# A change to a kernel

A Trainium2 kernel in raw Bass. Each change is traced through the code before it is run; then its result is given, and at the end why.

## The inputs

The reference program's inputs, by name, type and shape:

~~~text
x: float32 [1, 256, 256]
ctx_1024: float32 [1, 4096, 256]
mask_BxS2_bf1: bool [1, 4096]
L0_xattn_ln_x_g: float32 [256]
L0_xattn_ln_x_b: float32 [256]
L0_xattn_ln_l_g: float32 [256]
L0_xattn_ln_l_b: float32 [256]
L0_xattn_qn_g: float32 [64]
L0_xattn_kn_g: float32 [64]
L0_xattn_Wq: float32 [256, 1024]
L0_xattn_Wkv: float32 [256, 2048]
L0_xattn_Wout: float32 [1024, 256]
L0_xattn_bout: float32 [256]
L0_attn_Wq: float32 [256, 256]
L0_attn_bq: float32 [256]
L0_attn_Wk: float32 [256, 256]
L0_attn_bk: float32 [256]
L0_attn_Wv: float32 [256, 256]
L0_attn_bv: float32 [256]
L0_attn_Wo: float32 [256, 256]
L0_attn_bo: float32 [256]
L0_attn_Wfc: float32 [256, 256]
L0_attn_bfc: float32 [256]
L0_attn_proj: float32 [44, 16]
L0_ffn_Wg: float32 [256, 8]
L0_ffn_W1: float32 [8, 256, 1024]
L0_ffn_b1: float32 [8, 1024]
L0_ffn_W2: float32 [8, 1024, 256]
L0_ffn_b2: float32 [8, 256]
L0_ffn_Ws1: float32 [256, 1024]
L0_ffn_bs1: float32 [1024]
L0_ffn_Ws2: float32 [1024, 256]
L0_ffn_bs2: float32 [256]
~~~

## The kernel

This version passes the check below. Parts that the changes do not touch are left out, as marked.

~~~python
from contextlib import ExitStack
import concourse.bass as bass
from concourse import mybir
ALU = mybir.AluOpType
ACT = mybir.ActivationFunctionType
AX_X = mybir.AxisListType.X
F32 = mybir.dt.float32
F32R = mybir.dt.float32r
U32 = mybir.dt.uint32
P = 128
D = 256
KD = D // P
NQ = 256
QT = NQ // P
NCTX = 4096
CT = NCTX // P
NT = CT + QT
H = 16
DH = 64
INNER = H * DH
HQ = 4
NQUAD = H // HQ
QW = HQ * DH
NTILES = NQUAD * NT
GT = 4
# ... lines 26 to 36 left out
F = 1024
FT = F // P
SHARED = 0.1
# ... lines 40 to 58 stand in the diff
        with eng.Fori(0, turns) as i:
            for c in range(per):
                body(Turn(first + c, per, i))
        first += turns * per
    for c in range(first, end):
        body(Turn(c, per))
class PerformerWeights:
    def __init__(self, hold, sem):
        self.w = {name: hold(name, [P, KD, D]) for name in ("Wq", "Wk", "Wv", "Wo", "Wfc")}
        self.columns = {name: hold(name, [P, KD]) for name in ("bq", "bk", "bo")}
        self.spread = {name: hold(name, [P, D]) for name in ("bv", "bfc")}
        self.proj_bd = hold("proj_bd", [P, H // KD, M])
        self.diag_bd = hold("diag_bd", [P, H // KD])
        self.pair_mask = hold("pair_mask", [PAIR, 2, VW])
        self.w_in, self.bias_in, self.proj_in = sem("f_w_in"), sem("f_bias_in"), sem("f_proj_in")
        self.blocks_zeroed, self.blocks_started = sem("f_blocks_zeroed"), sem("f_blocks_started")
        self.blocks_half, self.blocks_done = sem("f_blocks_half"), sem("f_blocks_done")
class ExpertWeights:
    def __init__(self, stay, sem):
        self.w1_raw = [stay(f"w1_raw{b}", [P, KD, F]) for b in range(2)]
        self.w2_raw = [stay(f"w2_raw{b}", [P, FT, D]) for b in range(2)]
        self.b1 = stay("b1", [P, E + 1, FT])
        self.w1_first = stay("w1_first", [P, KD, 2, F], F32R)
        self.w2_first = stay("w2_first", [P, FT, 2, D], F32R)
        self.w1_in, self.w2_in = [sem(f"w1_in{b}") for b in range(2)], [sem(f"w2_in{b}") for b in range(2)]
        self.b1_in = sem("b1_in")
        self.w1_hi, self.w1_lo, self.w2_hi, self.w2_lo = sem("w1_hi"), sem("w1_lo"), sem("w2_hi"), sem("w2_lo")
def perceiver_kernel(nc, a, out, only_attention=False):
    xn_dram = nc.dram_tensor("xn_parts", (NT, P, KD * 2 * P), F32).ap()
    with ExitStack() as outer:
        def sem(name):
            return outer.enter_context(nc.semaphore(name))
        def keep(name, shape, dt=F32):
            return outer.enter_context(nc.sbuf_tensor(name, shape, dt))
# ... lines 93 to 96 left out
        with ExitStack() as scope:
            def stay(name, shape, dt=F32):
                return scope.enter_context(nc.sbuf_tensor(name, shape, dt))
            attn_out = stay("attn_out", [P, NQUAD, HQ * NQ])
            weight_sum = stay("weight_sum", [P, NQUAD, HQ * NQ])
            wout = stay("wout", [P, H, 2, D], F32R)
            bout = stay("bout", [P, D])
            bout_in = sem("bout_in")
            with ExitStack() as inner:
                def hold(name, shape, dt=F32):
                    return inner.enter_context(nc.sbuf_tensor(name, shape, dt))
                wkv = hold("wkv", [P, NQUAD, KD, 2, 2 * QW], F32R)
                q_parts = hold("q_parts", [P, H, 2, NQ], F32R)
# ... lines 110 to 119 stand in the diff
                    return inner.enter_context(nc.sbuf_tensor("f_" + name, shape, dt))
                fw = PerformerWeights(hold, sem)
                attention_output(nc, sem, a, x_res, ident, attn_out, weight_sum, wout, bout, bout_in, fw, ew)
                if not only_attention:
                    performer(nc, sem, x_res, ident, neg_half, fw, ew)
            if not only_attention:
# ... lines 126 to 132 stand in the diff
        def sb(name, shape, dt=F32):
            return ctx.enter_context(nc.sbuf_tensor("p_" + name, shape, dt))
        def ring(n, name, shape, dt=F32):
            return [sb(f"{name}{b}", shape, dt) for b in range(n)]
        rows = ring(3, "rows", [P, GT, D])
        stats = ring(2, "stats", [P, GT, 6])
# ... lines 139 to 144 stand in the diff
        u = ring(2, "u", [P, KD, GT, P])
        latent_parts = sb("latent_parts", [P, QT, KD, 2, P], F32R)
# ... lines 147 to 153 stand in the diff
        gqk = sb("gqk", [P, DH])
        gq_col = sb("gq_col", [P, 2])
        gqk_col = sb("gqk_col", [P, 1])
        bound = sb("bound", [P, DH + 2])
        mask_raw = sb("mask_raw", [P, CT], mybir.dt.uint8)
        mask_f = sb("mask_f", [P, CT])
        q_ss, q_ms, q_rms = sb("q_ss", [P, QT, H]), sb("q_ms", [P, QT, H]), sb("q_rms", [P, QT, H])
        qn = attn_out[:].rearrange("p q n -> p (q n)").rearrange("p (j h c d) -> p j h c d", j=QT, h=H, c=2)
        zt_ps = [ctx.enter_context(nc.psum_tensor(f"p_zt_ps{b}", [P, KD, GT * P], F32)) for b in range(2)]
        q_ps = ctx.enter_context(nc.psum_tensor("p_q_ps", [P, QT, INNER], F32))
        x_in, gains_in, gq_in, mask_in, wq_in = sem("x_in"), sem("gains_in"), sem("gq_in"), sem("mask_in"), sem("wq_in")
        rows_in, w_in = [sem(f"rows_in{b}") for b in range(3)], [sem(f"w_in{b}") for b in range(2)]
# ... lines 166 to 178 stand in the diff
            return QT if n == 0 else GT
        block = ctx.enter_context(nc.Block())
        @block.sync
        def _(sp):
            sp.dma_start(x_res[:], a["x"].rearrange("o (j p) d -> p (o j) d", p=P)).then_inc(x_in, 16)
            sp.dma_start(rows[1][:], ctx_rows[0]).then_inc(rows_in[1], 16)
            sp.dma_start(rows[2][:], ctx_rows[1]).then_inc(rows_in[2], 16)
            sp.dma_start(rows[0][:], ctx_rows[2]).then_inc(rows_in[0], 16)
# ... lines 187 to 193 stand in the diff
                             parts_of(n)[:, 0:t].bitcast(F32).rearrange("p t k s n -> p t (k s n)")).then_inc(parts_out[n % 2], 16)
            sp.wait_ge(parts_out[0], 16 * (groups // 2))
            sp.wait_ge(parts_out[1], 16 * (groups // 2))
        @block.gpsimd
        def _(pool):
# ... lines 199 to 207 left out
            def root(n):
                t = tiles_of(n)
                pool.wait_ge(eps_done, n + 1)
                nc.gpsimd.tensor_tensor(rstd[n % 2][:, 0:t], var_eps[n % 2][:, 0:t], neg_half[:, 0:t], ALU.pow).then_inc(root_done, 1)
            def weights_lo(quad):
                pool.wait_ge(w_hi, quad + 1)
                nc.gpsimd.tensor_tensor(wkv[:, quad, :, 1, :], w_raw[quad % 2][:], wkv[:, quad, :, 0, :].bitcast(F32),
                                        ALU.subtract).then_inc(w_lo, 1)
# ... lines 216 to 223 stand in the diff
            queries_root(0)
            root(5)
            queries_root(1)
            root(6)
            root(7)
            root(8)
            weights_lo(2)
            pool.wait_ge(wq_lo, 1)
# ... lines 232 to 235 left out
        def _(act):
            act.dma_start(wq_raw, a["L0_xattn_Wq"].rearrange("(k p) n -> p k n", p=P)).then_inc(wq_in, 16)
            with nc.allow_non_contiguous_dma(reason="a vector onto partitions"):
                for n, name in enumerate(("ln_l_g", "ln_l_b", "ln_x_g", "ln_x_b")):
                    act.dma_start(gains[:, n // 2, n % 2, :], a["L0_xattn_" + name].rearrange("(k p) -> p k", p=P)).then_inc(gains_in, 16)
                for n, name in enumerate(("qn_g", "kn_g")):
                    act.dma_start(gq[:, n, :], a["L0_xattn_" + name].partition_broadcast(P)).then_inc(gq_in, 16)
                    for c in range(2):
                        act.dma_start(gq_col[c * DH:(c + 1) * DH, n:n + 1], a["L0_xattn_" + name].rearrange("(p o) -> p o", o=1)).then_inc(gq_in, 16)
# ... lines 245 to 251 left out
            def affine_and_hi(n):
                t, which = tiles_of(n), 0 if n == 0 else 1
                act.wait_ge(zt_done, n + 1)
                if n >= 2:
                    act.wait_ge(lo_done, n - 1)
                for k in range(KD):
                    last = nc.scalar.activation(u[n % 2][:, k, 0:t].rearrange("p t n -> p (t n)"), zt_ps[n % 2][:, k, 0:t * P],
                                                ACT.Identity, scale=gains[:, which, 0, k:k + 1], bias=gains[:, which, 1, k:k + 1])
                last.then_inc(u_done, 1)
                act.wait_ge(u_done, n + 1)
                if n >= 2:
                    act.wait_ge(parts_out[n % 2], 16 * (n // 2))
# ... lines 264 to 269 stand in the diff
                    act.wait_ge(q_ss_done, j)
                nc.scalar.activation(q_sq.rearrange("p h d -> p (h d)"), q_ps[:, j, :], ACT.Square,
                                     scale=DH ** -0.5).then_inc(q_sq_done, 1)
# ... lines 273 to 278 stand in the diff
                                     ACT.Copy, scale=gqk_col[:]).then_inc(qt_hi, 1)
# ... lines 280 to 307 stand in the diff
            count = [0]
            def link(ins):
                count[0] += 1
                ins.then_inc(own, 1)
                dve.wait_ge(own, count[0])
            def statistics(n, src):
# ... lines 314 to 316 left out
                last.then_inc(stats_done, 1)
                dve.wait_ge(stats_done, n + 1)
                for j in range(t):
                    last = nc.vector.bn_aggr(mean_var[b][:, j, :], stats[b][:, j, :])
                last.then_inc(aggr_done, 1)
                dve.wait_ge(aggr_done, n + 1)
                nc.vector.tensor_scalar_add(var_eps[b][:, 0:t], mean_var[b][:, 0:t, 1], LN_EPS).then_inc(eps_done, 1)
# ... lines 324 to 332 stand in the diff
            def lo(n):
                b, t = n % 2, tiles_of(n)
                dve.wait_ge(hi_done, n + 1)
# ... lines 336 to 341 left out
            def mean_squares(j):
                dve.wait_ge(q_sq_done, j + 1)
                nc.vector.reduce_sum(q_ss[:, j, :], q_sq, AX_X).then_inc(q_ss_done, 1)
                dve.wait_ge(q_ss_done, j + 1)
# ... lines 346 to 356 stand in the diff
                                               gqk_col[:], q_parts[:, 4 * c:4 * c + 4, 0, :].bitcast(F32),
                                               ALU.mult, ALU.subtract).then_inc(qt_lo, 1)
# ... lines 359 to 364 left out
            for j in range(QT):
                link(nc.vector.tensor_scalar(z[1][:, j, :], x_res[:, j, :], first_mv[:, j, 0:1],
                                             first_rstd[:, j:j + 1], ALU.subtract, ALU.mult))
            statistics(0, z[1])
            statistics(1, arrived(1))
            normalise(0, z[1])
# ... lines 371 to 378 stand in the diff
            lo(1)
            normalise(3, rows[0])
            dve.wait_ge(gq_in, 16 * 6)
            nc.vector.scalar_tensor_tensor(gqk_col[:], gq_col[:, 0:1], DH ** -0.5, gq_col[:, 1:2], ALU.mult, ALU.mult).then_inc(col_done, 1)
# ... lines 383 to 415 left out
            qt_lo_part(3)
        @block.tensor
# ... lines 418 to 423 stand in the diff
                    for j in range(tiles_of(n)):
                        last = nc.tensor.transpose(zt_ps[n % 2][:, k, j * P:(j + 1) * P],
                                                   z[n % 2][:, j, k * P:(k + 1) * P], ident[:])
                last.then_inc(zt_done, 1)
# ... lines 428 to 432 left out
            pe.wait_ge(wq_lo, 1)
# ... lines 434 to 442 left out
            def transpose_queries(c):
                if c >= 2:
                    pe.wait_ge(qt_lo, c - 1)
                for h in range(4):
                    for j in range(QT):
# ... lines 448 to 454 stand in the diff
            transpose_queries(2)
            transpose_queries(3)
def part_products(nc, out, stationary, moving, kd=KD):
    terms = [(k, s, m) for k in range(kd) for s, m in ((0, 0), (0, 1), (1, 0))]
    for n, (k, s, m) in enumerate(terms):
# ... lines 460 to 470 stand in the diff
        k_ms = ring(4, "k_ms", [P, HQ])
        k_rms = ring(4, "k_rms", [P, HQ])
        bias_now = ring(4, "bias_now", [P, 1])
        kt = ring(2, "kt", [P, HQ * P], F32R)
        probs = ring(2, "probs", [P, HQ * NQ])
        probs_hi = ring(2, "probs_hi", [P, HQ * NQ], F32R)
        probs_lo = ring(2, "probs_lo", [P, HQ * NQ], F32R)
        wout_raw = ring(1, "wout_raw", [P, HQ, D])[0]
        kv_ps = ctx.enter_context(nc.psum_tensor("kv_ps", [P, 2 * QW], F32))
# ... lines 480 to 486 stand in the diff
        wout_in, wout_hi, wout_lo = sem("wout_in"), sem("wout_hi"), sem("wout_lo")
        p_hi, p_lo, pv_done, sum_done, out_kept = sem("p_hi"), sem("p_lo"), sem("pv_done"), sem("sum_done"), sem("out_kept")
# ... lines 489 to 502 stand in the diff
            return t.c // NT
        @block.sync
        def _(sp):
            def load(t, quad):
                if t.c >= 4:
                    sp.wait_ge(kv_done, t.n - 3)
                sp.dma_start(xn[t.slot][:].bitcast(F32).rearrange("p k s n -> p (k s n)"),
                             xn_dram[bass.ds((t + -quad * NT).n, 1)].rearrange("t p n -> p (t n)")).then_inc(xn_in[t.slot], 16)
# ... lines 511 to 517 stand in the diff
                run(sp, lambda t: load(t, quad), quad * NT + 4, (quad + 1) * NT, 4)
                if quad:
                    sp.wait_ge(wout_lo, quad)
                for c in range(2):
                    sp.dma_start(wout_raw[c * DH:(c + 1) * DH], wout_rows[:, quad * HQ:(quad + 1) * HQ, :]).then_inc(wout_in, 16)
        @block.tensor
        def _(pe):
            def project(t):
# ... lines 526 to 536 stand in the diff
                    last = nc.tensor.transpose(kt_ps[:, h * P:(h + 1) * P],
                                               kv[t.slot][:, h].bitcast(F32).rearrange("p s d -> p (s d)"), ident[:])
                last.then_inc(kt_done, 1)
# ... lines 540 to 549 stand in the diff
                                                part[b][:, h * NQ:(h + 1) * NQ],
                                                start=local == 0 and h % 2 == 0 and s == 0,
                                                stop=local == NT - 1 and s == 1, skip_group_check=True)
# ... lines 553 to 564 left out
            def step(s, quad):
                if exists(s + 1):
                    project(s + 1)
                if exists(s):
                    scores(s)
                if exists(s + -2):
                    weight_v(s + -2)
                if exists(s + 1):
                    transpose_k(s + 1)
            steps(pe, step)
        @block.scalar
        def _(act):
            def weights(t):
# ... lines 578 to 583 left out
                for h in range(HQ):
                    if h % 2 == 0:
                        act.wait_ge(s_done, t.n * 2 + (1 + h // 2))
                    last = nc.scalar.activation(probs[b][:, h * NQ:(h + 1) * NQ], s_ps[b][:, h * NQ:(h + 1) * NQ], ACT.Exp,
                                                scale=k_rms[t.slot][:, h:h + 1], bias=bias_now[t.slot][:])
# ... lines 589 to 595 left out
            def squares_and_hi(t):
# ... lines 597 to 599 left out
                nc.scalar.activation(k_sq[t.c % 2][:].rearrange("p h d -> p (h d)"), kv_ps[:, 0:QW], ACT.Square,
                                     scale=DH ** -0.5).then_inc(sq_done, 1)
# ... lines 602 to 604 left out
            def step(s, quad):
                if exists(s + 1):
                    squares_and_hi(s + 1)
                if exists(s):
                    weights(s)
                if exists(s + 1):
                    keep_kt(s + 1)
                if s.c % NT == NT - 2 and s.c > 0:
                    act.wait_ge(wout_in, 32 * (quad + 1))
                    nc.scalar.activation(wout[:, quad * HQ:(quad + 1) * HQ, 0, :], wout_raw[:], ACT.Copy).then_inc(wout_hi, 1)
            steps(act, step)
        @block.vector
        def _(dve):
            def split_weights(t):
# ... lines 619 to 621 left out
                for c in range(2):
                    two = slice(c * 2 * NQ, (c + 1) * 2 * NQ)
                    dve.wait_ge(exp_done, t.n * 2 + (1 + c))
                    nc.vector.tensor_copy(probs_hi[b][:, two], probs[b][:, two]).then_inc(p_hi, 1)
                    dve.wait_ge(p_hi, t.n * 2 + (1 + c))
                    nc.vector.tensor_tensor(probs_lo[b][:, two], probs[b][:, two], probs_hi[b][:, two].bitcast(F32),
# ... lines 628 to 635 stand in the diff
                nc.vector.reduce_sum(k_ss[t.slot][:], k_sq[t.c % 2][:], AX_X).then_inc(ss_done, 1)
                dve.wait_ge(ss_done, t.n + 1)
                nc.vector.tensor_scalar_max(k_ms[t.slot][:], k_ss[t.slot][:], RMS_FLOOR ** 2).then_inc(ms_done, 1)
            def step(s, quad):
                if exists(s + -1):
                    split_weights(s + -1)
                if exists(s + 1):
                    split_kv(s + 1)
                if s.c % NT == NT - 1 and s.c > 0:
                    dve.wait_ge(wout_hi, quad + 1)
                    nc.vector.tensor_tensor(wout[:, quad * HQ:(quad + 1) * HQ, 1, :], wout_raw[:],
# ... lines 647 to 653 stand in the diff
            def sum_weights(t):
                pool.wait_ge(exp_done, t.n * 2 + 2)
                if t.c >= 1:
# ... lines 657 to 659 left out
            def root(t):
                pool.wait_ge(ms_done, t.n + 1)
                if t.c >= 4:
                    pool.wait_ge(exp_done, t.n * 2 - 6)
                nc.gpsimd.tensor_tensor(k_rms[t.slot][:], k_ms[t.slot][:], neg_half[:, 0:HQ], ALU.pow).then_inc(rms_done, 1)
                nc.gpsimd.tensor_copy(bias_now[t.slot][:], score_bias[:, bass.ds((t + -quad_of(t) * NT).n, 1)]).then_inc(bias_done, 1)
            def step(s, quad):
                if exists(s + -1):
                    sum_weights(s + -1)
                if exists(s + 1):
                    root(s + 1)
            steps(pool, step)
def attention_output(nc, sem, a, x_res, ident, attn_out, weight_sum, wout, bout, bout_in, fw, ew):
    RING = 4
    CHUNKS = H * NQ // 512
    with ExitStack() as ctx:
        parts = ctx.enter_context(nc.sbuf_tensor("out_parts", [P, NQUAD, 2, HQ * NQ], F32R))
        sum_hi = ctx.enter_context(nc.sbuf_tensor("sum_hi", [P, 2, HQ * NQ], F32R))
        sum_lo = ctx.enter_context(nc.sbuf_tensor("sum_lo", [P, 2, HQ * NQ], F32R))
        chooser = ctx.enter_context(nc.sbuf_tensor("chooser", [P, CHUNKS, CHUNKS], F32R))
        chooser_f = ctx.enter_context(nc.sbuf_tensor("chooser_f", [P, CHUNKS, CHUNKS], F32))
        sums = ctx.enter_context(nc.sbuf_tensor("sums", [CHUNKS, 512], F32))
        inverse = ctx.enter_context(nc.sbuf_tensor("inverse", [P, 4, CHUNKS], F32))
        sum_ps = ctx.enter_context(nc.psum_tensor("sum_ps", [P, 512], F32))
        column_ps = ctx.enter_context(nc.psum_tensor("column_ps", [P, 4, CHUNKS], F32))
        y_ps = [ctx.enter_context(nc.psum_tensor(f"y_ps{b}", [P, QT, D], F32)) for b in range(RING)]
        chooser_started, chooser_done = sem("chooser_started"), sem("chooser_done")
# ... lines 687 to 692 left out
        def _(sp):
            for name, tile in fw.w.items():
                sp.dma_start(tile[:], a["L0_attn_" + name].rearrange("(k p) n -> p k n", p=P)).then_inc(fw.w_in, 16)
            with nc.allow_non_contiguous_dma(reason="a vector onto partitions"):
                for name, tile in fw.columns.items():
                    sp.dma_start(tile[:], a["L0_attn_" + name].rearrange("(k p) -> p k", p=P)).then_inc(fw.bias_in, 16)
            for name, tile in fw.spread.items():
                sp.dma_start(tile[:], a["L0_attn_" + name].partition_broadcast(P)).then_inc(fw.bias_in, 16)
            sp.wait_ge(fw.blocks_zeroed, 1)
            for h in range(H // KD):
                sp.dma_start(fw.proj_bd[DHP * h:DHP * (h + 1), h, :], a["L0_attn_proj"]).then_inc(fw.proj_in, 16)
            for e in range(2):
                sp.dma_start(ew.w1_raw[e][:], a["ffn_W1"][e].rearrange("(k p) f -> p k f", p=P)).then_inc(ew.w1_in[e], 16)
                sp.dma_start(ew.w2_raw[e][:], a["ffn_W2"][e].rearrange("(t p) n -> p t n", p=P)).then_inc(ew.w2_in[e], 16)
            sp.dma_start(ew.b1[:], a["ffn_b1"]).then_inc(ew.b1_in, 16)
        @block.gpsimd
        def _(pool):
            nc.gpsimd.memset(fw.proj_bd[:], 0.0).then_inc(fw.blocks_zeroed, 1)
            nc.gpsimd.memset(fw.diag_bd[:], 0.5 * DHP ** -0.5).then_inc(fw.blocks_started, 1)
            nc.gpsimd.memset(fw.pair_mask[:], 1.0).then_inc(fw.blocks_started, 1)
            for quad in range(NQUAD):
                pool.wait_ge(out_hi, quad + 1)
                nc.gpsimd.tensor_tensor(parts[:, quad, 1, :], attn_out[:, quad, :], parts[:, quad, 0, :].bitcast(F32),
                                        ALU.subtract).then_inc(out_lo, 1)
# ... lines 717 to 724 left out
        def _(act):
            def sums_hi_part(quad):
                if quad >= 2:
                    act.wait_ge(sums_used, quad - 1)
                nc.scalar.activation(sum_hi[:, quad % 2, :], weight_sum[:, quad, :], ACT.Copy).then_inc(sums_hi, 1)
            def output_hi(quad):
                nc.scalar.activation(parts[:, quad, 0, :], attn_out[:, quad, :], ACT.Copy).then_inc(out_hi, 1)
# ... lines 732 to 740 left out
        def _(pe):
            pe.wait_ge(chooser_done, 1)
            for n in range(CHUNKS):
                quad, at = n // 2, n % 2 * 512
                if n % 2 == 0:
                    pe.wait_ge(sums_lo, quad + 1)
                for s, part in enumerate((sum_hi, sum_lo)):
                    last = nc.tensor.matmul(sum_ps[0:CHUNKS, :], chooser[:, n, :], part[:, quad % 2, at:at + 512],
                                            start=n == 0 and s == 0, stop=n == CHUNKS - 1 and s == 1)
                if n % 2:
                    last.then_inc(sums_used, 1)
            pe.wait_ge(sums_kept, 1)
            for c in range(4):
                last = nc.tensor.transpose(column_ps[:, c, :], sums[:, c * P:(c + 1) * P], ident[0:CHUNKS, 0:CHUNKS])
            last.then_inc(columns_done, 1)
            for h in range(H):
# ... lines 757 to 759 left out
                if h >= RING:
                    pe.wait_ge(y_added, QT * (h - RING + 1))
                for j in range(QT):
                    at = (h % HQ) * NQ + j * P
                    last = part_products(nc, y_ps[h % RING][:, j, :], lambda k, s: parts[:, quad, s, at:at + P],
                                         lambda k, s: wout[:, h, s, :], 1)
                last.then_inc(y_done, 1)
        @block.vector
        def _(dve):
            nc.vector.memset(chooser_f[:], 0.0).then_inc(chooser_started, 1)
            dve.wait_ge(chooser_started, 1)
            nc.vector.memset(chooser_f[:].rearrange("p n m -> p (n m)")[:, 0::CHUNKS + 1], 1.0).then_inc(chooser_started, 1)
            dve.wait_ge(chooser_started, 2)
            nc.vector.tensor_copy(chooser[:], chooser_f[:]).then_inc(chooser_done, 1)
            dve.wait_ge(bout_in, 16)
            nc.vector.tensor_tensor(x_res[:], x_res[:], bout[:].unsqueeze(1).to_broadcast([P, QT, D]), ALU.add).then_inc(bout_added, 1)
            for quad in range(NQUAD):
                dve.wait_ge(sums_hi, quad + 1)
                nc.vector.tensor_tensor(sum_lo[:, quad % 2, :], weight_sum[:, quad, :], sum_hi[:, quad % 2, :].bitcast(F32),
                                        ALU.subtract).then_inc(sums_lo, 1)
            dve.wait_ge(sums_used, NQUAD)
            nc.vector.tensor_copy(sums[:], sum_ps[0:CHUNKS, :]).then_inc(sums_kept, 1)
# ... lines 782 to 785 left out
            for h in range(H):
                dve.wait_ge(y_done, h + 1)
                for j in range(QT):
# ... lines 789 to 791 left out
                    nc.vector.scalar_tensor_tensor(x_res[:, j, :], y_ps[h % RING][:, j, :], inverse[:, h % 2 * QT + j, h // 2:h // 2 + 1],
                                                   x_res[:, j, :], ALU.mult, ALU.add).then_inc(y_added, 1)
def row_norm(nc, dve, own, eps_done, root_done, src, dst, stats, mean_var, var_eps, rstd):
    for j in range(QT):
        last = nc.vector.bn_stats(stats[:, j, :], src[:, j, :])
# ... lines 797 to 799 left out
        last = nc.vector.bn_aggr(mean_var[:, j, :], stats[:, j, :])
# ... lines 801 to 805 left out
        last = nc.vector.tensor_scalar(dst[:, j, :], src[:, j, :], mean_var[:, j, 0:1], rstd[:, j:j + 1],
                                       ALU.subtract, ALU.mult)
    return last
def performer(nc, sem, x_res, ident, neg_half, fw, ew):
    HH = H // KD
    with ExitStack() as ctx:
        def sb(name, shape, dt=F32):
            return ctx.enter_context(nc.sbuf_tensor("f_" + name, shape, dt))
        w, columns, spread = fw.w, fw.columns, fw.spread
        stats, mean_var, var_eps, rstd = sb("stats", [P, QT, 6]), sb("mean_var", [P, QT, 2]), sb("var_eps", [P, QT]), sb("rstd", [P, QT])
# ... lines 816 to 830 left out
        own, eps_done, root_done, z_done, zt_done, zt_kept = (
# ... lines 832 to 851 left out
        def _(pe):
# ... lines 853 to 886 left out
            for g in range(NPAIR):
                for j in range(QT):
                    at = g * NQ + j * P
# ... lines 890 to 925 left out
        def _(act):
# ... lines 927 to 931 left out
            for n, name in enumerate(("bq", "bk")):
                for half in range(KD):
                    act.wait_ge(qk_done, n * KD + half + 1)
                    nc.scalar.activation(qk_t[:, n, half, :], ps[:, 4 + 2 * n + half, 0:NQ], ACT.Identity,
                                         bias=columns[name][:, half:half + 1])
                    nc.scalar.activation(qk_sq[:, n, half, :], ps[:, 4 + 2 * n + half, 0:NQ], ACT.Square,
                                         bias=columns[name][:, half:half + 1]).then_inc(qk_kept, 1)
            for n in range(2):
                side = feats[:, n].rearrange("p j m -> p (j m)")
# ... lines 941 to 945 left out
            for half in range(KD):
                last = nc.scalar.activation(h_t[:, half, :], ps[:, 2 + half, 0:NQ], ACT.Identity,
                                            bias=columns["bo"][:, half:half + 1])
            last.then_inc(ht_kept, 1)
        @block.vector
        def _(dve):
# ... lines 952 to 976 left out
            def subtract(n, most):
# ... lines 978 to 1012 left out
def experts(nc, sem, a, x_res, ident, neg_half, ew):
# ... lines 1014 to 1017 left out
    with ExitStack() as ctx:
        def sb(name, shape, dt=F32):
            return ctx.enter_context(nc.sbuf_tensor("e_" + name, shape, dt))
# ... lines 1021 to 1028 left out
        stats, mean_var, var_eps, rstd = sb("stats", [P, QT, 6]), sb("mean_var", [P, QT, 2]), sb("var_eps", [P, QT]), sb("rstd", [P, QT])
# ... lines 1030 to 1035 left out
        best_f, two = sb("best_f", [P, QT, 2]), sb("two", [P, QT, 4])
# ... lines 1037 to 1049 left out
        own, eps_done, root_done, z_done, zt_done, zt_kept = (
# ... lines 1051 to 1059 left out
        def _(sp):
            sp.dma_start(wg[:], a["L0_ffn_Wg"].rearrange("(k p) e -> p k e", p=P)).then_inc(wg_in, 16)
            sp.dma_start(b2[:], a["ffn_b2"]).then_inc(b2_in, 16)
            def load(t):
                e = bass.ds(t.n, 1)
                sp.wait_ge(w1_lo, t.n - 1)
                sp.dma_start(w1_raw[t.slot][:], a["ffn_W1"][e].rearrange("e (k p) f -> p (e k) f", p=P)).then_inc(w1_in[t.slot], 16)
                sp.wait_ge(w2_lo, t.n - 1)
                sp.dma_start(w2_raw[t.slot][:], a["ffn_W2"][e].rearrange("e (t p) n -> p (e t) n", p=P)).then_inc(w2_in[t.slot], 16)
# ... lines 1069 to 1140 left out
        def _(act):
# ... lines 1142 to 1168 left out
            for j in range(QT):
                last = nc.scalar.activation(gate_exp[:, j, :], gate_ps[:, j * E:(j + 1) * E], ACT.Exp,
                                            bias=neg_top[:, j:j + 1], accum_out=gate_sum[:, j:j + 1])
# ... lines 1172 to 1273 left out
        own, shared = arrays.pop("L0_ffn_" + name), arrays.pop(f"L0_ffn_{name[0]}s{name[1]}")
# ... lines 1275 to 1277 left out
~~~

## The check

Each version is built for the chip and then run in the instruction-level simulator with its race detector on. The run must end, and the outputs must be finite and agree with the reference within bounds. A version can fail by a data race, a semaphore race, a deadlock, NaN or inf, wrong values, a read of memory that it has not written, or a refusal by the build. The simulator fills memory that was never written with NaN and refuses most reads of bytes that still belong to an earlier tile.

## Change 1, to the kernel above

~~~diff
--- before.py
+++ after.py
@@ -40,19 +40,20 @@
 TOP_EPS = 1e-9
 NORM_LINKS = 2
 class Turn:
-    def __init__(self, c, per, i=None):
-        self.c, self.per, self.i = c, per, i
+    def __init__(self, c, per, i=None, ring=None):
+        self.c, self.per, self.i, self.ring = c, per, i, ring or per
     def __add__(self, k):
-        return Turn(self.c + k, self.per, self.i)
+        return Turn(self.c + k, self.per, self.i, self.ring)
     @property
     def n(self):
         return self.c if self.i is None else self.i * self.per + self.c
     @property
     def slot(self):
-        return self.c % self.per
+        return self.c % self.ring
     @property
     def lap(self):
-        return self.c // self.per if self.i is None else self.i + self.c // self.per
+        c = self.c // self.ring
+        return c if self.i is None else self.i * (self.per // self.ring) + c
 def run(eng, body, first, end, per):
     turns = (end - first) // per
     if turns > 1:
@@ -110,10 +111,12 @@
                 score_bias = hold("score_bias", [P, NT])
                 even_parts = hold("even_parts", [P, GT, KD, 2, P], F32R)
                 even_parts_out = sem("even_parts_out")
+                xn = [hold(f"xn{b}", [P, KD, 2, P], F32R) for b in range(4)]
+                xn_in = [sem(f"xn_in{b}") for b in range(4)]
                 prepare(nc, sem, a, xn_dram, x_res, ident, ones, neg_half, wkv, q_parts, score_bias, attn_out,
-                        weight_sum, even_parts, even_parts_out)
+                        weight_sum, wout, even_parts, even_parts_out, xn, xn_in)
                 attention(nc, sem, a, xn_dram, ident, neg_half, wkv, q_parts, score_bias, attn_out, weight_sum,
-                          even_parts_out, wout, bout, bout_in)
+                          even_parts_out, wout, bout, bout_in, xn, xn_in)
             ew = ExpertWeights(stay, sem)
             with ExitStack() as inner:
                 def hold(name, shape, dt=F32):
@@ -126,7 +129,7 @@
                 experts(nc, sem, a, x_res, ident, neg_half, ew)
         store_result(nc, sem, out, x_res)
 def prepare(nc, sem, a, xn_dram, x_res, ident, ones, neg_half, wkv, q_parts, score_bias, attn_out,
-            weight_sum, even_parts, even_parts_out):
+            weight_sum, wout, even_parts, even_parts_out, xn, xn_in):
     groups = NG + 1
     ctx_rows = a["ctx_1024"].rearrange("o (g j p) d -> g p (o j) d", p=P, j=GT)
     with ExitStack() as ctx:
@@ -139,6 +142,7 @@
         mean_var = ring(2, "mean_var", [P, GT, 2])
         var_eps = ring(2, "var_eps", [P, GT])
         rstd = ring(2, "rstd", [P, GT])
+        shift = ring(2, "shift", [P, GT])
         first_stats, first_mv = sb("first_stats", [P, QT, 6]), sb("first_mv", [P, QT, 2])
         first_var, first_rstd = sb("first_var", [P, QT]), sb("first_rstd", [P, QT])
         z = ring(2, "z", [P, GT, D])
@@ -147,7 +151,7 @@
         odd_parts = sb("odd_parts", [P, GT, KD, 2, P], F32R)
         gains = sb("gains", [P, 2, 2, KD])
         w_raw = ring(2, "w_raw", [P, KD, 2 * QW])
-        wq = sb("wq", [P, KD, 2, INNER], F32R)
+        wq = wout[:, 0:KD * 2 * INNER // (2 * D)].rearrange("p h s n -> p (h s n)").rearrange("p (k s n) -> p k s n", k=KD, s=2)
         wq_raw = weight_sum[:, 0:KD, :]
         q_sq = weight_sum[:, KD, :].rearrange("p (h d) -> p h d", h=H)
         gq = sb("gq", [P, 2, DH])
@@ -166,13 +170,13 @@
         parts_out = [even_parts_out, sem("odd_parts_out")]
         ident_zeroed, const_done, ident_done = sem("ident_zeroed"), sem("const_done"), sem("ident_done")
         first_eps, first_root, first_done = sem("first_eps"), sem("first_root"), sem("first_done")
-        own, stats_done, aggr_done, eps_done, root_done = (
-            sem("p_own"), sem("stats_done"), sem("aggr_done"), sem("eps_done"), sem("root_done"))
+        shift_done, z_second, own, stats_done, aggr_done, eps_done, root_done = (
+            sem("shift_done"), sem("z_second"), sem("p_own"), sem("stats_done"), sem("aggr_done"), sem("eps_done"), sem("root_done"))
         z_done, zt_done, u_done, hi_done, lo_done = sem("z_done"), sem("zt_done"), sem("u_done"), sem("hi_done"), sem("lo_done")
         w_hi, w_lo, wq_hi, wq_lo = sem("w_hi"), sem("w_lo"), sem("wq_hi"), sem("wq_lo")
         q_done, q_sq_done, q_ss_done, q_ms_done, q_rms_done, qn_done = (
             sem("q_done"), sem("q_sq_done"), sem("q_ss_done"), sem("q_ms_done"), sem("q_rms_done"), sem("qn_done"))
-        qt_done, qt_hi, qt_lo, col_done = sem("qt_done"), sem("qt_hi"), sem("qt_lo"), sem("col_done")
+        qn_twice, qt_done, qt_hi, qt_lo, col_done = sem("qn_twice"), sem("qt_done"), sem("qt_hi"), sem("qt_lo"), sem("col_done")
         def parts_of(n):
             return latent_parts if n == 0 else (even_parts, odd_parts)[n % 2]
         def tiles_of(n):
@@ -187,7 +191,12 @@
             for n in range(groups):
                 if n >= 1 and n + 3 < groups:
                     sp.wait_ge(z_done, n + 1)
+                    sp.wait_ge(z_second, n)
                     sp.dma_start(rows[n % 3][:], ctx_rows[n + 2]).then_inc(rows_in[n % 3], 16)
+                if n == groups - 2:
+                    sp.wait_ge(parts_out[1], 16)
+                    for t in range(len(xn)):
+                        sp.dma_start(xn[t][:].bitcast(F32).rearrange("p k s n -> p (k s n)"), xn_dram[t]).then_inc(xn_in[t], 16)
                 t, first = tiles_of(n), CT if n == 0 else (n - 1) * GT
                 sp.wait_ge(lo_done, n + 1)
                 sp.dma_start(xn_dram[first:first + t, :, :].rearrange("t p n -> p t n"),
@@ -216,8 +225,11 @@
             def queries_root(j):
                 pool.wait_ge(q_ms_done, j + 1)
                 nc.gpsimd.tensor_tensor(q_rms[:, j, :], q_ms[:, j, :], neg_half[:, 0:H], ALU.pow).then_inc(q_rms_done, 1)
-            for n in range(4):
+            for n in range(3):
                 root(n)
+            pool.wait_ge(wq_hi, 1)
+            nc.gpsimd.tensor_tensor(wq[:, :, 1, :], wq_raw, wq[:, :, 0, :].bitcast(F32), ALU.subtract).then_inc(wq_lo, 1)
+            root(3)
             weights_lo(0)
             root(4)
             weights_lo(1)
@@ -264,6 +276,14 @@
                 for k in range(KD):
                     last = nc.scalar.activation(parts_of(n)[:, 0:t, k, 0, :], u[n % 2][:, k, 0:t], ACT.Copy)
                 last.then_inc(hi_done, 1)
+            def normalise_second(n):
+                act.wait_ge(shift_done, n)
+                if n >= 2:
+                    act.wait_ge(zt_done, n - 1)
+                for j in range(GT // 2, GT):
+                    last = nc.scalar.activation(z[n % 2][:, j, :], rows[n % 3][:, j, :], ACT.Identity,
+                                                scale=rstd[n % 2][:, j:j + 1], bias=shift[n % 2][:, j:j + 1])
+                last.then_inc(z_second, 1)
             def squares(j):
                 act.wait_ge(q_done, j + 1)
                 if j:
@@ -273,6 +293,9 @@
             def weights_hi(quad):
                 act.wait_ge(w_in[quad % 2], 32 * (quad // 2 + 1))
                 nc.scalar.activation(wkv[:, quad, :, 0, :], w_raw[quad % 2][:], ACT.Copy).then_inc(w_hi, 1)
+            def repeat_queries(j):
+                act.wait_ge(qn_done, j + 1)
+                nc.scalar.activation(qn[:, j, :, 1, :], qn[:, j, :, 0, :], ACT.Copy).then_inc(qn_twice, 1)
             def keep_qt(c):
                 act.wait_ge(qt_done, c + 1)
                 nc.scalar.activation(q_parts[:, 4 * c:4 * c + 4, 0, :], q_ps[:, c % 2, :].rearrange("p (h q) -> p h q", h=4),
@@ -280,28 +303,38 @@
             act.wait_ge(wq_in, 16)
             nc.scalar.activation(wq[:, :, 0, :], wq_raw, ACT.Copy).then_inc(wq_hi, 1)
             act.wait_ge(gains_in, 64)
+            normalise_second(1)
             affine_and_hi(0)
+            normalise_second(2)
             affine_and_hi(1)
             weights_hi(0)
             affine_and_hi(2)
+            normalise_second(3)
             weights_hi(1)
             squares(0)
             affine_and_hi(3)
+            normalise_second(4)
             squares(1)
             affine_and_hi(4)
+            normalise_second(5)
             for quad in range(2, NQUAD):
                 act.wait_ge(w_lo, quad - 1)
                 load_weights(quad)
             affine_and_hi(5)
+            normalise_second(6)
+            repeat_queries(0)
             affine_and_hi(6)
+            normalise_second(7)
+            repeat_queries(1)
             weights_hi(2)
+            affine_and_hi(7)
+            normalise_second(8)
             act.wait_ge(col_done, 1)
             keep_qt(0)
-            affine_and_hi(7)
             keep_qt(1)
             weights_hi(3)
+            affine_and_hi(8)
             keep_qt(2)
-            affine_and_hi(8)
             keep_qt(3)
         @block.vector
         def _(dve):
@@ -324,9 +357,11 @@
             def normalise(n, src):
                 b = n % 2
                 dve.wait_ge(root_done, n + 1)
+                if n:
+                    nc.vector.scalar_tensor_tensor(shift[b][:], mean_var[b][:, :, 0], -1.0, rstd[b][:], ALU.mult, ALU.mult).then_inc(shift_done, 1)
                 if n >= 2:
                     dve.wait_ge(zt_done, n - 1)
-                for j in range(tiles_of(n)):
+                for j in range(QT if n == 0 else GT // 2):
                     last = nc.vector.tensor_scalar(z[b][:, j, :], src[:, j, :], mean_var[b][:, j, 0:1],
                                                    rstd[b][:, j:j + 1], ALU.subtract, ALU.mult)
                 last.then_inc(z_done, 1)
@@ -346,11 +381,8 @@
                 nc.vector.tensor_scalar_max(q_ms[:, j, :], q_ss[:, j, :], RMS_FLOOR ** 2).then_inc(q_ms_done, 1)
             def scale_queries(j):
                 dve.wait_ge(q_rms_done, j + 1)
-                heads = [P, H, DH]
-                for c in range(2):
-                    last = nc.vector.tensor_tensor(qn[:, j, :, c, :], q_ps[:, j, :].rearrange("p (h d) -> p h d", d=DH),
-                                                   q_rms[:, j, :].unsqueeze(2).to_broadcast(heads), ALU.mult)
-                last.then_inc(qn_done, 1)
+                nc.vector.tensor_tensor(qn[:, j, :, 0, :], q_ps[:, j, :].rearrange("p (h d) -> p h d", d=DH),
+                                        q_rms[:, j, :].unsqueeze(2).to_broadcast([P, H, DH]), ALU.mult).then_inc(qn_done, 1)
             def qt_lo_part(c):
                 dve.wait_ge(qt_hi, c + 1)
                 nc.vector.scalar_tensor_tensor(q_parts[:, 4 * c:4 * c + 4, 1, :], q_ps[:, c % 2, :].rearrange("p (h q) -> p h q", h=4),
@@ -371,8 +403,6 @@
             link(nc.vector.memset(score_bias[:, CT:NT], 0.0))
             normalise(1, rows[1])
             statistics(2, arrived(2))
-            dve.wait_ge(wq_hi, 1)
-            nc.vector.tensor_tensor(wq[:, :, 1, :], wq_raw, wq[:, :, 0, :].bitcast(F32), ALU.subtract).then_inc(wq_lo, 1)
             normalise(2, rows[2])
             lo(0)
             statistics(3, arrived(3))
@@ -418,6 +448,8 @@
         def _(pe):
             def transposes(n):
                 pe.wait_ge(z_done, n + 1)
+                if n:
+                    pe.wait_ge(z_second, n)
                 if n >= 2:
                     pe.wait_ge(u_done, n - 1)
                 for k in range(KD):
@@ -448,7 +480,7 @@
                         at = h * NQ + j * P
                         last = nc.tensor.transpose(q_ps[:, c % 2, at:at + P], qn[:, j, 4 * c + h].rearrange("p c d -> p (c d)"), ident[:])
                 last.then_inc(qt_done, 1)
-            pe.wait_ge(qn_done, QT)
+            pe.wait_ge(qn_twice, QT)
             transpose_queries(0)
             transpose_queries(1)
             transposes(8)
@@ -460,11 +492,12 @@
         last = nc.tensor.matmul(out, stationary(k, s), moving(k, m), start=n == 0, stop=n == len(terms) - 1)
     return last
 def attention(nc, sem, a, xn_dram, ident, neg_half, wkv, q_parts, score_bias, attn_out, weight_sum,
-              even_parts_out, wout, bout, bout_in):
+              even_parts_out, wout, bout, bout_in, xn, xn_in):
+    RING = 4
+    UNROLL = 2 * RING
     with ExitStack() as ctx:
         def ring(n, name, shape, dt=F32):
             return [ctx.enter_context(nc.sbuf_tensor(f"{name}{b}", shape, dt)) for b in range(n)]
-        xn = ring(4, "xn", [P, KD, 2, P], F32R)
         kv = ring(4, "kv", [P, 2 * HQ, 2, DH], F32R)
         k_sq = ring(2, "k_sq", [P, HQ, DH])
         k_ss = ring(4, "k_ss", [P, HQ])
@@ -480,7 +513,6 @@
         kt_ps = ctx.enter_context(nc.psum_tensor("kt_ps", [P, HQ * P], F32))
         s_ps = [ctx.enter_context(nc.psum_tensor(f"s_ps{b}", [P, HQ * NQ], F32)) for b in range(2)]
         o_ps = ctx.enter_context(nc.psum_tensor("o_ps", [P, HQ * NQ], F32))
-        xn_in = [sem(f"xn_in{b}") for b in range(4)]
         kv_done, sq_done, kv_hi, kv_lo = sem("kv_done"), sem("sq_done"), sem("kv_hi"), sem("kv_lo")
         ss_done, ms_done, rms_done, bias_done = sem("ss_done"), sem("ms_done"), sem("rms_done"), sem("bias_done")
         kt_done, kt_kept, s_done, exp_done = sem("kt_done"), sem("kt_kept"), sem("s_done"), sem("exp_done")
@@ -489,14 +521,15 @@
         block = ctx.enter_context(nc.Block())
         def steps(eng, step):
             for s in (-1, 0, 1, 2):
-                step(Turn(s, 4), 0)
+                step(Turn(s, UNROLL, ring=RING), 0)
+            turns = (NT - 5) // UNROLL
             for quad in range(NQUAD):
                 first = quad * NT + 3
-                with eng.Fori(0, 7) as i:
-                    for c in range(4):
-                        step(Turn(first + c, 4, i), quad)
-                for s in range(first + 28, (quad + 1) * NT + 3 if quad + 1 < NQUAD else NTILES + 2):
-                    step(Turn(s, 4), quad)
+                with eng.Fori(0, turns) as i:
+                    for c in range(UNROLL):
+                        step(Turn(first + c, UNROLL, i, RING), quad)
+                for s in range(first + turns * UNROLL, (quad + 1) * NT + 3 if quad + 1 < NQUAD else NTILES + 2):
+                    step(Turn(s, UNROLL, ring=RING), quad)
         def exists(t):
             return 0 <= t.c < NTILES
         def quad_of(t):
@@ -511,7 +544,8 @@
             wout_rows = a["L0_xattn_Wout"].rearrange("(h d) n -> d h n", d=DH)
             for quad in range(NQUAD):
                 for c in range(4):
-                    load(Turn(quad * NT + c, 4), quad)
+                    if quad:
+                        load(Turn(quad * NT + c, 4), quad)
                 if quad == 0:
                     sp.dma_start(bout[:], a["L0_xattn_bout"].partition_broadcast(P)).then_inc(bout_in, 16)
                     sp.wait_ge(even_parts_out, 16 * ((NG + 2) // 2))
@@ -526,11 +560,11 @@
                 quad = quad_of(t)
                 pe.wait_ge(xn_in[t.slot], (t.lap + 1) * 16)
                 if t.c >= 1:
-                    pe.wait_ge(kv_lo, t.n)
+                    pe.wait_ge(kv_lo, t.n * 2)
                 part_products(nc, kv_ps[:], lambda k, s: xn[t.slot][:, k, s, :],
                               lambda k, s: wkv[:, quad, k, s, :]).then_inc(kv_done, 1)
             def transpose_k(t):
-                pe.wait_ge(kv_lo, t.n + 1)
+                pe.wait_ge(kv_lo, t.n * 2 + 1)
                 if t.c >= 1:
                     pe.wait_ge(kt_kept, t.n)
                 for h in range(HQ):
@@ -540,10 +574,10 @@
             def weight_v(t):
                 local = t.c % NT
                 pe.wait_ge(p_lo, t.n * 2 + 2)
-                if local == 0 and t.c:
-                    pe.wait_ge(out_kept, t.c // NT)
                 b = t.c % 2
                 for h in range(HQ):
+                    if local == 0 and t.c and h % 2 == 0:
+                        pe.wait_ge(out_kept, (t.c // NT - 1) * 2 + 1 + h // 2)
                     for s, part in enumerate((probs_hi, probs_lo)):
                         last = nc.tensor.matmul(o_ps[:, h * NQ:(h + 1) * NQ],
                                                 kv[t.slot][:, HQ + h].rearrange("p s d -> p (s d)"),
@@ -628,8 +662,9 @@
                                             ALU.subtract).then_inc(p_lo, 1)
             def split_kv(t):
                 dve.wait_ge(kv_hi, t.n + 1)
-                nc.vector.tensor_tensor(kv[t.slot][:, :, 1, :], kv_ps[:].rearrange("p (h d) -> p h d", d=DH),
-                                        kv[t.slot][:, :, 0, :].bitcast(F32), ALU.subtract).then_inc(kv_lo, 1)
+                for side in (slice(0, HQ), slice(HQ, 2 * HQ)):
+                    nc.vector.tensor_tensor(kv[t.slot][:, side, 1, :], kv_ps[:].rearrange("p (h d) -> p h d", d=DH)[:, side],
+                                            kv[t.slot][:, side, 0, :].bitcast(F32), ALU.subtract).then_inc(kv_lo, 1)
                 dve.wait_ge(sq_done, t.n + 1)
                 if t.c >= 4:
                     dve.wait_ge(rms_done, t.n - 3)
@@ -647,7 +682,9 @@
                                             wout[:, quad * HQ:(quad + 1) * HQ, 0, :].bitcast(F32), ALU.subtract).then_inc(wout_lo, 1)
                 if exists(s + -2) and (s.c - 2) % NT == NT - 1:
                     dve.wait_ge(pv_done, s.c - 1)
-                    nc.vector.tensor_copy(attn_out[:, (s.c - 2) // NT, :], o_ps[:]).then_inc(out_kept, 1)
+                    for c in range(2):
+                        two = slice(c * 2 * NQ, (c + 1) * 2 * NQ)
+                        nc.vector.tensor_copy(attn_out[:, (s.c - 2) // NT, two], o_ps[:, two]).then_inc(out_kept, 1)
             steps(dve, step)
         @block.gpsimd
         def _(pool):
~~~

### Trace

1. Hunks in order.
- `Turn` gains `ring`. `slot` and `lap` use it, and `n` still uses `per`.
- `xn` and `xn_in` move to the inner scope and are passed to `prepare` and `attention`.
- `shift` ring of 2, `[P, GT]`.
- `wq` becomes a view of `wout`.
- New semaphores `shift_done`, `z_second`, `qn_twice`.
- SP also waits `z_second` and issues the first four `xn` loads at n = 7.
- The `wq` lo part moves from Vector to Pool, between root(2) and root(3).
- Scalar gets `normalise_second` (tiles 2 and 3 of each context group) and `repeat_queries`; its order changes.
- Vector writes `shift` and normalises only two tiles; `scale_queries` writes one copy.
- PE waits on `z_second` and `qn_twice`.
- Attention unrolls by 8 over a ring of 4, `kv_lo` counts two per tile, and `out_kept` counts two per quad.

2. Turn arithmetic. NT = 34, so `turns = (NT - 5) // UNROLL` = 29 // 8 = 3. For quad 0 the head is s = -1..2, the loop covers 3..26, and the tail is 27..36. Quad 1 starts at 37. In quad 3 the loop is 105..128 and the tail 129..137. Nothing is skipped or repeated. In the loop c % 4 is unaffected by adding 8i, so slots hold. The tile at c = 4, i = 1 has n = 12 and lap 2·1 + 1 = 3, giving a wait of 64 on `xn_in[0]`: the fourth load of slot 0 (tiles 0, 4, 8, 12). Correct.

3. Do static tests inside the loop misfire? s.c % 34 runs over 3..10, so `NT - 2`, `NT - 1` and the quad-end copy never match. `weight_v` sees local 1..8, so neither `start` nor `stop` belongs there. Local 0 falls at s = 34q + 2, in the head or a tail. `run` leaves `ring` at `per`, so other users keep their slots.

4. `wq` view. KD*2*INNER//(2*D) = 4096 // 512 = 8 heads. `wout[:, 0:8]` holds 4096 contiguous elements, which split into 2 × 2 × 1024. The dtype stays F32R. Attention writes `wout` only after `wout_in` and late tiles, after the query products. Space in `prepare`: minus 16 KiB for `wq`, plus 8 KiB for `xn`, plus 32 bytes; it shrinks. Attention's total does not change.

5. The moved subtraction runs on Pool with SBUF operands `wq_raw` and `wq`, the same kind of operands as `weights_lo`. It waits `wq_hi` 1, and `wq_lo` still goes to PE. Scalar produces `wq_hi` before its first wait on `shift_done`, so root(3) cannot be locked behind it.

6. Early `xn` loads. Tiles 0..3 are written by group n = 1, through `parts_out[1]`. Could `sp.wait_ge(parts_out[1], 16)` be met by partial counts of n = 1, 3 and 5? The Trainium skill's DMA page warns of precisely that for shared semaphores. Scalar waits `parts_out[n % 2]` at `16 * (n // 2)` before filling group 3 (16) and group 5 (32). SP issues those stores only after the matching `lo_done`. Store 3 is therefore issued after store 1 is complete, so the 16 is unambiguous. Attention skips only quad 0's first four loads. Tile 4 onward still comes after `even_parts_out` reaches 80 and after `kv_done`.

7. Split normalisation, z and rows. `z_second` reaches n after group n. PE waits both `z_done` n + 1 and `z_second` n. Scalar waits `zt_done` n - 1 before overwriting z. For n = 1, Vector uses only z[1] tiles 0 and 1 (first as the latent source, then for group 1), while Scalar writes tiles 2 and 3: disjoint. SP reloads rows[n % 3] only after both halves are done. `arrived` is reached by Scalar through Vector's `shift_done`.

8. `shift` value: -mean·rstd, all four tiles of a context group, with `mean_var` complete by `aggr_done` and `rstd` by `root_done`. x·rstd + shift is the same formula. Both pointer operands are [P, 1] in SBUF.

9. Does Scalar's new read of `rstd[n % 2]` race with Pool's root(n + 2), or its read of `shift` with Vector's write before `zt_done`? Root(3) follows `statistics(3)`, after `lo(0)` with `hi_done` 1, which Scalar signals after second(1). Root(4) follows `statistics(4)`, after `lo(1)`, and second(2) precedes `affine_and_hi(1)`. Root(5) follows `weights_lo(1)`, which waits `w_hi` 2, signalled after second(3). Root(6) follows `queries_root(1)`, which rests on `squares(1)`, after second(4). The Vector write of `shift` waits the corresponding root, so it is covered too.

10. Root(7) needs second(5), and root(8) needs second(6). On Pool, roots 6, 7 and 8 are adjacent. The row arrivals give only `z_second` 4 and 5. A guard would be `lo(5)` before `statistics(7)` and `lo(6)` before `statistics(8)`; those Vector lines are left out. This stays open, and is the main risk.

11. Deadlock. Second(2) needs `normalise(2)`, printed before `lo(1)`. Second(3) needs `normalise(3)`, after `lo(1)`, which needs only `affine_and_hi(1)`, earlier on Scalar. From n = 3 on, `affine_and_hi(n - 1)` precedes second(n), so a `lo(n - 1)` before `normalise(n)` is safe. Second(8) precedes `keep_qt(0)`; a cycle would need `qt_lo_part(0)` before `normalise(8)` on Vector, an unseen order. `affine_and_hi(8)` needs transposes(8), which PE issues before `transpose_queries(2)`.

12. Queries. Scalar copies half 0 to half 1 after `qn_done` j + 1. PE waits `qn_twice` 2, which also covers Vector's read of `q_ps` before PE overwrites it.

13. `kv_lo`. `project(t)` waits 2n: both halves of the previous tile have been read from the one `kv_ps` bank. `transpose_k` waits 2n + 1 and reads heads 0..3, the first half. `weight_v(t)` reads the V half; PE has already passed `project(t + 1)`, which waited 2t + 2. Closed on PE itself.

14. `out_kept`. At c = 34, h = 0 waits 1 and h = 2 waits 2; at c = 68 the waits are 3 and 4. Each 512-column copy is exactly one 2 KiB bank, so PE enters bank 0 while Vector reads bank 1 only. `start` per bank matches.

15. Weighing. Everything printed closes. The riskiest new access is Scalar's read of `rstd` and `shift`; it is closed for roots 3 to 6 by `hi_done`, `w_hi` and `q_sq_done`, but rests on unseen order for roots 7 and 8. A fault there would be a data race, ahead of a cycle around `keep_qt(0)`. No printed line shows either, so the forecast is a pass with reserve.

Verdict before the run: it passes the check (chance of passing: 69 in 100).

### Result

The version failed with a data race.

~~~text
RaceCondition: Single-core race (core 0)
WRITE(p_rstd1) without proper synchronization with prior op READ(p_rstd1) which is Activation instruction #50, but this WRITE is only synchronized with Activation instructions through #49.
Prior Instruction I-226 : ACT Activation wait:S[zt_done]>=4 out=[dt.float32@p_z1_set+512:[[1024, 128], [1, 256]]] in=[dt.float32@p_rows2_set+512:[[1024, 128], [1, 256]], dt.float32@p_shift1_set+2:[[4, 128], [1, 1]], dt.float32@p_rstd1_set+2:[[4, 128], [1, 1]], 0] func=ActivationFunctionType.Identity 
Current Instruction I-133 :  PL TensorTensor wait:S[eps_done]>=8 out=[dt.float32@p_rstd1_set:[[4, 128], [1, 4]]] in=[dt.float32@p_var_eps1_set:[[4, 128], [1, 4]], dt.float32@neg_half_set:[[32, 128], [1, 4]]] op=AluOpType.pow  update:S[root_done]++1
~~~

## Trying a fix

Step 10 found it: `eps_done` 8 is root(7) writing `rstd[1]`; `zt_done` 4 and offset 2 are normalise_second(5)'s read for j = 2, Activation #50. Pool's ordering ends at #49, so `root` must wait `z_second` n - 2, which covers root(8) and the `shift` rewrite too.

~~~diff
--- before.py
+++ after.py
@@ -218,4 +218,6 @@
                 t = tiles_of(n)
                 pool.wait_ge(eps_done, n + 1)
+                if n >= 3:
+                    pool.wait_ge(z_second, n - 2)
                 nc.gpsimd.tensor_tensor(rstd[n % 2][:, 0:t], var_eps[n % 2][:, 0:t], neg_half[:, 0:t], ALU.pow).then_inc(root_done, 1)
             def weights_lo(quad):
~~~

`z_second` reaches n - 2 only after Scalar's second read of group n - 2, so each Pool rewrite of `rstd` follows it, and Vector's `shift` write follows through `root_done`. Only Scalar raises the count, in order. Second(5) needs root(5) and second(6) needs root(6), both earlier on Pool, so no cycle shows in printed lines. No space is added. The left-out Vector and PE order, or a race hidden so far, remains the risk; a pass is likely. Chance of passing: 86 in 100.

The patched version passed the check.

The run confirms the order that `root` was missing; the patched version was not run on a chip. The patch cures the fault. Step 9 already ordered roots 3 to 6, so the wait adds order at root(7), and at root(8) unless left-out Vector lines order that one already; no run tried root(8) alone. It keeps all of the change and gives up only the overlap of those roots with the Scalar reads of the same slot, which was the fault.

## Why change 1 failed

The deciding rule is write-after-read across engines: an order on the slot's Vector reader does not cover its Scalar reader. The message shows it, and the Trainium skill's architecture page calls unsynchronised concurrent access to the same memory a real hazard, so a chip could scale tiles 2 and 3 of group 5 by group 7's factor (not run). Before the change, `rstd` was read by Vector's `normalise`, on the engine that later increments `eps_done`.

The trace in hindsight. Step 10 reached the exact pair, "Root(7) needs second(5)", and named a guard, `lo(5)` before `statistics(7)`. It left the point open, and step 15 turned that into a pass.

The printed opening gives the stagger: `normalise(2, rows[2])`, `lo(0)`, `statistics(3, arrived(3))`, later `lo(1)`, `normalise(3, rows[0])`. So `statistics(n)` is backed by `lo(n - 3)`, and if that continues, `statistics(7)` has only `lo(4)` before it. Scalar's printed order puts `normalise_second(5)` after `affine_and_hi(4)`, so `lo(4)` cannot cover it. By that pattern `hi_done` alone would also fail root(5) and root(6), where step 9 found other guards. Root(7) has no such neighbour.

Root(8) against `normalise_second(6)` looks exposed in the same way; the patched version orders both. Step 9's extension to Vector's write of `shift`, "so it is covered too", was argued only as far as root(6). In the patched version the wait in `root` carries it to groups 7 and 8 through `root_done`.

Step 13's reason for the V half fails at the last tile, for which no `project(t + 1)` exists. There `weight_v` is ordered by its wait on `p_lo`, which Vector raises for that tile after its `split_kv`, so no fault follows.

To carry over. When part of a ring buffer's reading moves to another engine, check for each reuse that the writer is ordered, directly or through a chain of waits on other engines, behind an increment on that engine's read, on a later compute instruction of that engine or on its drain. A guard borrowed from neighbouring work must be checked at the last trips, where that work is absent.
